# A change to a kernel

A Trainium2 kernel in raw Bass. Each change is traced through the code before it is run; then its result is given, and at the end why.

## The inputs

From the reference program:

~~~python
kernel_name = 'mk_adj_resnorm_d2_adj_r2_86e014'
~~~

The reference program's inputs, by name, type and shape:

~~~text
x: float32 [16, 512, 256]
adj: int32 [16, 512, 512]
L0_gnn_attn_w: float32 [3, 512]
L0_gnn_attn_b: float32 [3]
L0_gnn_W1: float32 [3, 256, 1024]
L0_gnn_b1: float32 [3, 1024]
L0_gnn_W2: float32 [3, 1024, 256]
L0_gnn_b2: float32 [3, 256]
L0_gnn_g1: float32 [3, 256]
L0_gnn_beta1: float32 [3, 256]
L0_gnn_g2: float32 [3, 256]
L0_gnn_beta2: float32 [3, 256]
L1_gnn_W: float32 [256, 256]
L1_gnn_a: float32 [512, 1]
~~~

## The kernel

This version passes the check below.

~~~python
import concourse.bass as bass
from concourse import mybir
from contextlib import ExitStack
B, N, D, F = 16, 512, 256, 1024
FFN_LAYERS = 3
LAST = FFN_LAYERS
LAYERS = FFN_LAYERS + 1
P = 128
NT = N // P
DT = D // P
FT = F // P
EPS = 1e-5
SLOPE = 0.2
MASKED = 9e15
TOP = 16
STREAMS = LAYERS
ORDER = (2, 1, 0, 3)
ROUNDS = B + LAYERS - 1
SLOTS = ROUNDS * LAYERS
HIDDEN = 3
BODY = STREAMS * LAYERS
FIRST_STEP = -3
LOOP_FIRST = (LAYERS - 1) * LAYERS + 2
LOOP_COUNT = (SLOTS - LAYERS * (LAYERS - 1) - 2 - LOOP_FIRST) // BODY
def slot(j):
    if not 0 <= j < SLOTS:
        return None
    layer = ORDER[j % LAYERS]
    b = j // LAYERS - layer
    return (layer, b) if 0 <= b < B else None
def is_ffn(j):
    return slot(j) is not None and slot(j)[0] < FFN_LAYERS
def is_last(j):
    return slot(j) is not None and slot(j)[0] == LAST
def is_skip(j):
    return slot(j) is not None and slot(j)[0] == FFN_LAYERS - 1
def is_first(j):
    return slot(j) is not None and slot(j)[0] == 0
def is_any(j):
    return slot(j) is not None
def before(kind, j):
    return sum(1 for m in range(max(0, min(j, SLOTS))) if kind(m))
def hidden(k, f):
    return (FT * before(is_ffn, k) + f) % HIDDEN
def dots_at(k):
    return (2, 3) if is_last(k + 1) else (5, 6) if is_last(k) else (3, 6)
def scores_at(k):
    return 4 if is_last(k + 1) else 6
class Step:
    def __init__(self, k, turn=None):
        self.k, self.turn = k, turn
    def count(self, kind, j, per, extra=0):
        c = per * before(kind, j) + extra
        if self.turn is None:
            return c
        return self.turn * (per * (before(kind, LOOP_FIRST + BODY) - before(kind, LOOP_FIRST))) + c
    def batch(self, j):
        b = slot(j)[1]
        return b if self.turn is None else self.turn * STREAMS + b
def run_steps(engine, step):
    for k in range(FIRST_STEP, LOOP_FIRST):
        step(Step(k))
    with engine.Fori(0, LOOP_COUNT) as turn:
        for k in range(LOOP_FIRST, LOOP_FIRST + BODY):
            step(Step(k, turn))
    for k in range(LOOP_FIRST + LOOP_COUNT * BODY, SLOTS + 1):
        step(Step(k))
def gnn_kernel(nc, x, adj, attn_w, attn_b, W1, b1, W2, b2, g1, beta1, g2, beta2, W, a, out):
    f32, f32r, bf16, i32 = (mybir.dt.float32, mybir.dt.float32r, mybir.dt.bfloat16, mybir.dt.int32)
    ALU = mybir.AluOpType
    ACT = mybir.ActivationFunctionType
    x_v = x.rearrange("b (t p) d -> b p t d", p=P)
    out_v = out.rearrange("b (t p) d -> b p t d", p=P)
    adj_v = adj.rearrange("b (t p) j -> b p t j", p=P)
    ctx = ExitStack()
    with ctx:
        def sb(name, shape, dt=f32):
            return ctx.enter_context(nc.sbuf_tensor(name, shape, dt))
        def bank(name):
            return ctx.enter_context(nc.psum_tensor(name, [P, 512], f32))
        def sem(name):
            return ctx.enter_context(nc.semaphore(name))
        w1h = sb("w1h", [P, FFN_LAYERS, DT, F], f32r)
        w1l = sb("w1l", [P, FFN_LAYERS, DT, F], f32r)
        w2h = sb("w2h", [P, FFN_LAYERS, FT, D], f32r)
        w2l = sb("w2l", [P, FFN_LAYERS, FT, D], f32r)
        wg = sb("wg", [P, DT, D])
        attn_b_w = sb("attn_b_w", [P, FFN_LAYERS, 2, D])
        a_b = sb("a_b", [P, 2, D])
        b2_b = sb("b2_b", [P, FFN_LAYERS, D])
        g1_b = sb("g1_b", [P, FFN_LAYERS, D])
        beta1_b = sb("beta1_b", [P, FFN_LAYERS, D])
        g2_b = sb("g2_b", [P, FFN_LAYERS, D])
        beta2_b = sb("beta2_b", [P, FFN_LAYERS, D])
        attn_bias = sb("attn_bias", [P, FFN_LAYERS])
        b1_col = sb("b1_col", [P, FFN_LAYERS * FT])
        ident = sb("ident", [P, P])
        minus_half = sb("minus_half", [P, NT])
        waited = sb("waited", [P, NT])
        feat = [sb(f"feat{q}", [P, NT, D]) for q in range(STREAMS)]
        mask = [sb(f"mask{q}", [P, NT, N], bf16) for q in range(STREAMS)]
        wh = sb("wh", [P, NT, D])
        prob = [sb(f"prob{i}", [P, NT, N]) for i in range(2)]
        small = sb("small", [P, N])
        hid = [sb(f"hid{i}", [P, NT, D]) for i in range(2)]
        hTh = sb("hTh", [P, DT, N], f32r)
        hTl = sb("hTl", [P, DT, N], f32r)
        gf = sb("gf", [P, 2, N])
        gh = sb("gh", [P, HIDDEN, N], f32r)
        gl = sb("gl", [P, 2, N], f32r)
        dot = sb("dot", [P, 2, 2, NT])
        source = sb("source", [P, 2, NT])
        carrier = sb("carrier", [P, 3, NT])
        low = sb("low", [P, 2, NT])
        den = sb("den", [P, 2, NT])
        rden = sb("rden", [P, NT])
        top = sb("top", [P, 2, TOP])
        stats = {n: sb(f"stats_{n}", [P, NT, 6]) for n in ("att", "fin", "ffn", "skip")}
        mom = {n: sb(f"mom_{n}", [P, NT, 2]) for n in ("att", "fin", "ffn", "skip")}
        veps = {n: sb(f"veps_{n}", [P, NT]) for n in ("att", "fin", "ffn", "skip")}
        rstd = {n: sb(f"rstd_{n}", [P, NT]) for n in ("att", "fin", "ffn", "skip")}
        tb = [bank(f"tb{i}") for i in range(2)]
        fb = [bank(f"fb{i}") for i in range(2)]
        yb = [bank(f"yb{i}") for i in range(2)]
        ab = [bank(f"ab{i}") for i in range(2)]
        sj = tb[0]
        consts_loaded = sem("consts_loaded")
        ident_ready = sem("ident_ready")
        weights_in = [sem(f"weights_in{i}") for i in range(2)]
        weights_hi = sem("weights_hi")
        weights_lo = sem("weights_lo")
        x_loaded = sem("x_loaded")
        adj_loaded = sem("adj_loaded")
        diag_loaded = sem("diag_loaded")
        skip_added = sem("skip_added")
        stored = sem("stored")
        hT_out = sem("hT_out")
        pT_out = sem("pT_out")
        agg_out = sem("agg_out")
        last_pT_out = sem("last_pT_out")
        last_agg_out = sem("last_agg_out")
        sj_out = sem("sj_out")
        up_out = sem("up_out")
        down_out = sem("down_out")
        xT_out = sem("xT_out")
        wh_out = sem("wh_out")
        hTh_done = sem("hTh_done")
        pT_copied = sem("pT_copied")
        last_pT_copied = sem("last_pT_copied")
        small_done = sem("small_done")
        relu_done = sem("relu_done")
        exp_done = sem("exp_done")
        gelu_done = sem("gelu_done")
        xT_copied = sem("xT_copied")
        wh_copied = sem("wh_copied")
        elu_exp = sem("elu_exp")
        hTl_done = sem("hTl_done")
        gl_done = sem("gl_done")
        dots_done = sem("dots_done")
        masked_done = sem("masked_done")
        cut_done = sem("cut_done")
        elu_in = sem("elu_in")
        ab_read = sem("ab_read")
        last_ab_read = sem("last_ab_read")
        att_var = sem("att_var")
        att_norm = sem("att_norm")
        fin_sum = sem("fin_sum")
        fin_var = sem("fin_var")
        fin_norm = sem("fin_norm")
        ffn_sum = sem("ffn_sum")
        ffn_var = sem("ffn_var")
        ffn_norm = sem("ffn_norm")
        skip_var = sem("skip_var")
        skip_norm = sem("skip_norm")
        mask_made = sem("mask_made")
        diag_made = sem("diag_made")
        score_made = sem("score_made")
        plus_b2 = sem("plus_b2")
        att_rstd = sem("att_rstd")
        fin_rstd = sem("fin_rstd")
        ffn_rstd = sem("ffn_rstd")
        skip_rstd = sem("skip_rstd")
        def stream(j):
            return slot(j)[1] % STREAMS
        chunks = []
        for l in range(FFN_LAYERS):
            for d in range(DT):
                chunks.append((W1[l].rearrange("(d p) n -> p d n", p=P)[:, d, :],
                               w1h[:, l, d, :], w1l[:, l, d, :]))
            for h in range(2):
                rows = slice(h * FT // 2, (h + 1) * FT // 2)
                chunks.append((W2[l].rearrange("(f p) n -> p f n", p=P)[:, rows, :],
                               w2h[:, l, rows, :].rearrange("p f n -> p (f n)"),
                               w2l[:, l, rows, :].rearrange("p f n -> p (f n)")))
        def staged(c):
            return feat[2 + c % 2][:, :, :].rearrange("p t d -> p (t d)")
        def chunks_at(k):
            return range(4 * k + 4, 4 * k + 8) if k in (0, 1) else ()
        def load_views():
            yield wg[:, :, :], W.rearrange("(d p) n -> p d n", p=P)
            yield attn_b_w[:, :, :, :].rearrange("p l s d -> p (l s d)"), attn_w.rearrange("l d -> (l d)")
            yield a_b[:, :, :].rearrange("p s d -> p (s d)"), a.rearrange("d o -> (d o)")
            for dst, src in ((b2_b, b2), (g1_b, g1), (beta1_b, beta1), (g2_b, g2), (beta2_b, beta2)):
                yield dst[:, :, :].rearrange("p l d -> p (l d)"), src.rearrange("l d -> (l d)")
            yield attn_bias[:, :], attn_b
        N_CONSTS = 10
        block = ctx.enter_context(nc.Block())
        @block.sync
        def _(sp):
            for n, (dst, src) in enumerate(load_views()):
                if n:
                    src = src.partition_broadcast(P)
                sp.dma_start(dst, src).then_inc(consts_loaded, 16)
            with nc.allow_non_contiguous_dma(reason="one small load of a bias, turned"):
                sp.dma_start(b1_col[:, :], b1.rearrange("l (f p) -> p (l f)", p=P)).then_inc(consts_loaded, 16)
            def load_chunk(c):
                src, dst = chunks[c][0], staged(c)
                if c >= 2:
                    sp.wait_ge(weights_lo, c - 1)
                if len(src.shape) == 3:
                    dst = dst.rearrange("p (f n) -> p f n", n=D)
                sp.dma_start(dst, src).then_inc(weights_in[c % 2], 16)
            for c in range(4):
                load_chunk(c)
            def step(s):
                k = s.k
                j = k + 3
                if is_first(j):
                    if is_last(k):
                        sp.wait_ge(fin_sum, s.count(is_last, k + 1, 1))
                    elif before(is_first, j):
                        sp.wait_ge(dots_done, s.count(is_any, j - 3, 1))
                    sp.dma_start(feat[stream(j)][:, :, :], x_v[s.batch(j)]).then_inc(x_loaded, 16)
                if k == FIRST_STEP + 2:
                    for c in range(4, len(chunks)):
                        load_chunk(c)
                if is_last(k - 1):
                    sp.wait_ge(fin_norm, s.count(is_last, k, 1))
                    sp.dma_start(out_v[s.batch(k - 1)], wh[:, :, :]).then_inc(stored, 16)
            run_steps(sp, step)
            sp.wait_ge(stored, 16 * B)
        @block.gpsimd
        def _(pool):
            g = nc.gpsimd
            g.memset(ident[:, :], 0.0).then_inc(ident_ready, 1)
            g.memset(minus_half[:, :], -0.5).then_inc(ident_ready, 1)
            pool.wait_ge(ident_ready, 2)
            g.affine_select(out=ident[:, :], in_=ident[:, :], compare_op=ALU.not_equal, fill=1.0,
                            base=0, pattern=[[-1, P]], channel_multiplier=1).then_inc(ident_ready, 1)
            pool.wait_ge(ident_ready, 3)
            pool.wait_ge(consts_loaded, 16 * N_CONSTS)
            def power(kind):
                return g.tensor_tensor(rstd[kind][:, :], veps[kind][:, :], minus_half[:, :], ALU.pow)
            def may_wait():
                g.tensor_tensor(waited[:, :], minus_half[:, :], minus_half[:, :], ALU.mult)
                pool.drain()
            def load_adjacency(s, j):
                if is_first(j):
                    if before(is_any, j - 2):
                        pool.wait_ge(masked_done, s.count(is_any, j - 2, NT))
                        may_wait()
                    g.dma_start(mask[stream(j)][:, :, :], adj_v[s.batch(j)]).then_inc(adj_loaded, 16)
                if is_last(j):
                    pool.wait_ge(masked_done, s.count(is_any, j - 6, NT))
                    may_wait()
                    for t in range(NT):
                        cols = slice(t * P, (t + 1) * P)
                        g.dma_start(mask[stream(j)][:, t, cols], adj_v[s.batch(j)][:, t, cols])\
                         .then_inc(diag_loaded, 16)
            def masks(s, j, t):
                if is_first(j):
                    if t == 0:
                        pool.wait_ge(adj_loaded, s.count(is_first, j + 1, 16))
                        may_wait()
                    tile = mask[stream(j)][:, t, :]
                    g.tensor_scalar(tile, tile, 0.0, -MASKED, ALU.is_le, ALU.mult)
                    pool.drain()
                    diag = mask[stream(j)][:, t, t * P:(t + 1) * P]
                    g.affine_select(out=diag, in_=diag, compare_op=ALU.not_equal, fill=0.0, base=0,
                                    pattern=[[-1, P]], channel_multiplier=1).then_inc(mask_made, 1)
                if is_last(j):
                    if t == 0:
                        pool.wait_ge(diag_loaded, s.count(is_last, j + 1, 16 * NT))
                        may_wait()
                    diag = mask[stream(j)][:, t, t * P:(t + 1) * P]
                    g.tensor_scalar(diag, diag, 0.0, -MASKED, ALU.is_le, ALU.mult).then_inc(diag_made, 1)
            def score_sum(s, j, t):
                pool.wait_ge(relu_done, s.count(is_any, j, NT, t + 1))
                p = prob[j % 2][:, t, :]
                g.tensor_tensor(p, p, small[:, :], ALU.add).then_inc(score_made, 1)
            def step(s):
                k = s.k
                if is_ffn(k):
                    l = slot(k)[0]
                    pool.wait_ge(hT_out, s.count(is_ffn, k + 1, DT))
                    h = hid[k % 2][:, :, :]
                    bias = b2_b[:, l:l + 1, :].to_broadcast([P, NT, D])
                    g.tensor_tensor(h, h, bias, ALU.add).then_inc(plus_b2, 1)
                if is_skip(k - 2):
                    pool.wait_ge(skip_var, s.count(is_skip, k - 1, 1))
                    power("skip").then_inc(skip_rstd, 1)
                if is_ffn(k - 1):
                    pool.wait_ge(ffn_var, s.count(is_ffn, k, 1))
                    power("ffn").then_inc(ffn_rstd, 1)
                load_adjacency(s, k + 4)
                if is_skip(k - 1):
                    pool.wait_ge(ffn_norm, s.count(is_ffn, k, 1))
                    may_wait()
                    g.dma_start(feat[stream(k - 1)][:, :, :], x_v[s.batch(k - 1)], accum_op=ALU.add)\
                     .then_inc(skip_added, 16)
                for t in range(NT):
                    masks(s, k + 2, t)
                if is_ffn(k + 1):
                    pool.wait_ge(att_var, s.count(is_ffn, k + 2, 1))
                    power("att").then_inc(att_rstd, 1)
                if is_last(k - 1):
                    pool.wait_ge(fin_var, s.count(is_last, k, 1))
                    power("fin").then_inc(fin_rstd, 1)
                if is_any(k + 2):
                    for t in range(NT):
                        score_sum(s, k + 2, t)
            run_steps(pool, step)
        @block.scalar
        def _(act):
            ac = nc.scalar
            def split_high(c):
                act.wait_ge(weights_in[c % 2], 16 * (c // 2 + 1))
                ac.activation(chunks[c][1], staged(c), ACT.Copy).then_inc(weights_hi, 1)
            for c in range(4):
                split_high(c)
            act.wait_ge(consts_loaded, 16 * N_CONSTS)
            def exponentials(s, j, t):
                act.wait_ge(masked_done, s.count(is_any, j, NT, t + 1))
                p = prob[j % 2][:, t, :]
                ac.activation(p, p, ACT.Exp, bias=low[:, j % 2, t:t + 1], scale=-1.0,
                              accum_out=den[:, j % 2, t:t + 1]).then_inc(exp_done, 1)
            def copy_pT(s, j, t):
                if is_last(j):
                    turned, copied, kind = last_pT_out, last_pT_copied, is_last
                else:
                    turned, copied, kind = pT_out, pT_copied, is_ffn
                act.wait_ge(turned, s.count(kind, j, NT, t + 1))
                ac.activation(prob[j % 2][:, t, :], tb[t % 2][:, :], ACT.Copy).then_inc(copied, 1)
            def source_scores(s, j, t):
                if t == 0:
                    act.wait_ge(sj_out, s.count(is_any, j + 1, 1))
                    if before(is_any, j):
                        act.wait_ge(score_made, s.count(is_any, j, NT))
                    ac.activation(small[:, :], sj[:, :], ACT.Copy, scale=SLOPE).then_inc(small_done, 1)
                    act.wait_ge(small_done, s.count(is_any, j + 1, 1))
                    if is_last(j - 2):
                        act.wait_ge(last_agg_out, s.count(is_last, j - 1, NT))
                ac.activation(prob[j % 2][:, t, :], small[:, :], ACT.Relu, bias=source[:, j % 2, t:t + 1],
                              scale=(1.0 - SLOPE) / SLOPE).then_inc(relu_done, 1)
            def step(s):
                k = s.k
                for f in range(FT):
                    if is_ffn(k):
                        l = slot(k)[0]
                        act.wait_ge(up_out, s.count(is_ffn, k, FT, f + 1))
                        if f >= HIDDEN or before(is_ffn, k):
                            act.wait_ge(down_out, s.count(is_ffn, k, FT, f + 1 - HIDDEN))
                        if f >= 2 or before(is_ffn, k):
                            act.wait_ge(gl_done, s.count(is_ffn, k, FT, f - 1))
                        if f == 0 and is_last(k - 1):
                            act.wait_ge(cut_done, s.count(is_last, k, NT))
                        b, i = b1_col[:, l * FT + f:l * FT + f + 1], hidden(k, f)
                        ac.activation(gh[:, i, :], fb[f % 2][:, :], ACT.Gelu, bias=b)
                        ac.activation(gf[:, f % 2, :], fb[f % 2][:, :], ACT.Gelu, bias=b).then_inc(gelu_done, 1)
                    if f == 0 and is_any(k + 1) and not is_last(k):
                        for t in range(NT):
                            source_scores(s, k + 1, t)
                    if is_any(k + 1) and f == 1 and not is_last(k):
                        for t in range(NT):
                            exponentials(s, k + 1, t)
                    j = k + 2
                    if f == 0 and is_last(j):
                        for d in range(DT):
                            act.wait_ge(xT_out, s.count(is_last, j, DT, d + 1))
                            ac.activation(prob[j % 2][:, d, :], tb[d][:, :], ACT.Copy).then_inc(xT_copied, 1)
                    if f == 1 and is_last(j):
                        if before(is_last, j):
                            act.wait_ge(stored, s.count(is_last, j, 16))
                        for h in range(2):
                            act.wait_ge(wh_out, s.count(is_last, j, 2, h + 1))
                            rows = wh[:, 2 * h:2 * h + 2, :].rearrange("p t d -> p (t d)")
                            ac.activation(rows, ab[h][:, :], ACT.Copy).then_inc(wh_copied, 1)
                    if is_ffn(k + 1):
                        if f == 1:
                            copy_pT(s, k + 1, 0)
                            copy_pT(s, k + 1, 1)
                        if f == (1 if is_last(k) else 2):
                            copy_pT(s, k + 1, 2)
                            copy_pT(s, k + 1, 3)
                        if f == 6:
                            for d in range(DT):
                                act.wait_ge(hT_out, s.count(is_ffn, k + 1, DT, d + 1))
                                ac.activation(hTh[:, d, :], tb[d][:, :], ACT.Copy).then_inc(hTh_done, 1)
                    if is_last(k - 1) and f == 1:
                        act.wait_ge(elu_in, s.count(is_last, k, 1))
                        ac.activation(wh[:, :, :], wh[:, :, :], ACT.Exp).then_inc(elu_exp, 1)
                    if is_last(k) and 2 <= f <= 5:
                        copy_pT(s, k, f - 2)
                    if is_last(k + 1):
                        if is_any(k + 2) and f in (5, 6):
                            source_scores(s, k + 2, 2 * f - 10)
                            source_scores(s, k + 2, 2 * f - 9)
                if is_last(k + 1):
                    if is_any(k + 2):
                        for t in range(NT):
                            exponentials(s, k + 2, t)
                for c in chunks_at(k):
                    split_high(c)
            run_steps(act, step)
        @block.vector
        def _(dve):
            v = nc.vector
            def split_low(c):
                dve.wait_ge(weights_hi, c + 1)
                v.tensor_tensor(chunks[c][2], staged(c), chunks[c][1].bitcast(f32), ALU.subtract)\
                 .then_inc(weights_lo, 1)
            for c in range(4):
                split_low(c)
            dve.wait_ge(consts_loaded, 16 * N_CONSTS)
            def moments(kind, rows, done):
                dve.drain()
                for t in range(NT):
                    v.bn_aggr(mom[kind][:, t, :], stats[kind][:, t, :])
                dve.drain()
                v.tensor_scalar(veps[kind][:, :], mom[kind][:, :, 1], EPS, None, ALU.add).then_inc(done, 1)
            def variance(kind, rows, done):
                dve.drain()
                for t in range(NT):
                    v.bn_stats(stats[kind][:, t, :], rows[:, t, :])
                moments(kind, rows, done)
            def centre(kind, rows, dst, gamma):
                for t in range(NT):
                    v.scalar_tensor_tensor(out=dst[:, t, :], in0=rows[:, t, :], scalar=mom[kind][:, t, 0:1],
                                           in1=gamma, op0=ALU.subtract, op1=ALU.mult)
                dve.drain()
            def scale(kind, rows, dst, beta, done):
                for t in range(NT):
                    last = v.scalar_tensor_tensor(out=dst[:, t, :], in0=rows[:, t, :], scalar=rstd[kind][:, t:t + 1],
                                                  in1=beta, op0=ALU.mult, op1=ALU.add)
                last.then_inc(done, 1)
            def normalise(kind, rows, dst, done):
                for t in range(NT):
                    last = v.tensor_scalar(dst[:, t, :], rows[:, t, :], mom[kind][:, t, 0:1],
                                           rstd[kind][:, t:t + 1], ALU.subtract, ALU.mult)
                last.then_inc(done, 1)
            def cut(s, j, t):
                p, rest = prob[j % 2][:, t, :], ab[1][:, :] if t < 3 else gf[:, 0, :]
                dve.wait_ge(exp_done, s.count(is_any, j, NT, t + 1))
                v.tensor_copy(carrier[:, 0, t:t + 1], minus_half[:, t:t + 1])
                v.max(top[:, t % 2, 0:8], p)
                dve.drain()
                v.match_replace(rest, top[:, t % 2, 0:8], p, -1.0)
                dve.drain()
                v.max(top[:, t % 2, 8:16], rest)
                dve.drain()
                v.scalar_tensor_tensor(out=p, in0=p, scalar=top[:, t % 2, TOP - 1:TOP], in1=p,
                                       op0=ALU.is_ge, op1=ALU.mult).then_inc(cut_done, 1)
            def masked_scores(s, j, t):
                dve.wait_ge(score_made, s.count(is_any, j, NT, t + 1))
                if t == 0:
                    dve.wait_ge(mask_made, s.count(is_first, j + 1, NT))
                    if before(is_last, j + 1):
                        dve.wait_ge(diag_made, s.count(is_last, j + 1, NT))
                v.tensor_copy(carrier[:, 1, t:t + 1], minus_half[:, t:t + 1])
                p = prob[j % 2][:, t, :]
                v.tensor_tensor_reduce(out=p, in0=p, in1=mask[stream(j)][:, t, :], scale=-1.0, scalar=3e38, op0=ALU.add,
                                       op1=ALU.min, accum_out=low[:, j % 2, t:t + 1]).then_inc(masked_done, 1)
            def dots(s, j, n):
                l = slot(j)[0]
                if l == LAST:
                    rows, vec = wh, a_b[:, n, :]
                    dve.wait_ge(wh_copied, s.count(is_last, j + 1, 2))
                else:
                    rows, vec = feat[stream(j)], attn_b_w[:, l, n, :]
                    if l == 0:
                        dve.wait_ge(x_loaded, s.count(is_first, j + 1, 16))
                for t in range(NT):
                    if is_last(j - 2):
                        products = hid[j % 2][:, t, :]
                    else:
                        products = prob[j % 2][:, 2 * n + t // 2, t % 2 * D:(t % 2 + 1) * D]
                    v.tensor_tensor_reduce(out=products, in0=rows[:, t, :], in1=vec, scale=1.0, scalar=0.0, op0=ALU.mult,
                                           op1=ALU.add, accum_out=dot[:, j % 2, n, t:t + 1])
                if n == 1 or is_last(j - 2):
                    dve.drain()
                if n == 1:
                    bias = 0.0 if l == LAST else attn_bias[:, l:l + 1]
                    v.tensor_scalar(source[:, j % 2, :], dot[:, j % 2, 0, :], bias, 1.0 - SLOPE,
                                    ALU.add, ALU.mult).then_inc(dots_done, 1)
            def attended(s, j, h):
                q, rows = stream(j), hid[j % 2]
                if h == 0:
                    dve.drain()
                    dve.wait_ge(exp_done, s.count(is_any, j + 1, NT))
                    v.reciprocal(rden[:, :], den[:, j % 2, :])
                    dve.drain()
                if is_last(j):
                    dve.wait_ge(last_agg_out, s.count(is_last, j, NT, 2 * h + 2))
                else:
                    dve.wait_ge(agg_out, s.count(is_ffn, j, NT, 2 * h + 2))
                for t in (2 * h, 2 * h + 1):
                    got = ab[h][:, (t % 2) * D:(t % 2 + 1) * D]
                    if is_last(j):
                        last = v.tensor_scalar(rows[:, t, :], got, rden[:, t:t + 1], None, ALU.mult)
                    else:
                        last = v.scalar_tensor_tensor(out=rows[:, t, :], in0=got, scalar=rden[:, t:t + 1],
                                                      in1=feat[q][:, t, :], op0=ALU.mult, op1=ALU.add)
                last.then_inc(last_ab_read if is_last(j) else ab_read, 1)
                if not is_last(j):
                    dve.drain()
                    for t in (2 * h, 2 * h + 1):
                        v.bn_stats(stats["att"][:, t, :], rows[:, t, :])
            def step(s):
                k = s.k
                for f in range(FT):
                    if is_ffn(k):
                        dve.wait_ge(gelu_done, s.count(is_ffn, k, FT, f + 1))
                        if f >= 2 or before(is_ffn, k):
                            dve.wait_ge(down_out, s.count(is_ffn, k, FT, f - 1))
                        high = gh[:, hidden(k, f), :].bitcast(f32)
                        v.tensor_tensor(gl[:, f % 2, :], gf[:, f % 2, :], high, ALU.subtract)\
                         .then_inc(gl_done, 1)
                    if is_any(k + 1) and f == 1 and not is_last(k):
                        for t in range(NT):
                            masked_scores(s, k + 1, t)
                    if f == 0:
                        if is_ffn(k - 1):
                            h = hid[(k - 1) % 2]
                            dve.wait_ge(down_out, s.count(is_ffn, k, FT))
                            dve.wait_ge(plus_b2, s.count(is_ffn, k, 1))
                            for i in range(2):
                                rows = h[:, 2 * i:2 * i + 2, :].rearrange("p t d -> p (t d)")
                                v.tensor_tensor(rows, yb[i][:, :], rows, ALU.add).then_inc(ffn_sum, 1)
                    if f == 1:
                        if is_ffn(k - 1):
                            variance("ffn", hid[(k - 1) % 2], ffn_var)
                        if is_last(k):
                            cut(s, k, 3)
                    if f == 2 and is_ffn(k - 1):
                        centre("ffn", hid[(k - 1) % 2], feat[stream(k - 1)], g2_b[:, slot(k - 1)[0], :])
                    if f == 2 and is_last(k) and is_ffn(k + 1):
                        attended(s, k + 1, 0)
                    if f == 3 and is_last(k) and is_ffn(k + 1):
                        h = hid[(k + 1) % 2]
                        attended(s, k + 1, 1)
                        moments("att", h, att_var)
                        centre("att", h, h, g1_b[:, slot(k + 1)[0], :])
                    if f == (4 if is_last(k) else 2) and is_ffn(k - 1):
                        dve.wait_ge(ffn_rstd, s.count(is_ffn, k, 1))
                        rows = feat[stream(k - 1)]
                        scale("ffn", rows, rows, beta2_b[:, slot(k - 1)[0], :], ffn_norm)
                        dve.drain()
                    if is_ffn(k + 1):
                        l, h = slot(k + 1)[0], hid[(k + 1) % 2]
                        if f == 3 and not is_last(k):
                            attended(s, k + 1, 0)
                        if f == 4 and not is_last(k):
                            attended(s, k + 1, 1)
                            moments("att", h, att_var)
                            centre("att", h, h, g1_b[:, l, :])
                        if f == 5:
                            dve.wait_ge(att_rstd, s.count(is_ffn, k + 2, 1))
                            scale("att", h, h, beta1_b[:, l, :], att_norm)
                        if f == 6:
                            for d in range(DT):
                                dve.wait_ge(hTh_done, s.count(is_ffn, k + 1, DT, d + 1))
                                v.tensor_tensor(hTl[:, d, :], tb[d][:, :], hTh[:, d, :].bitcast(f32), ALU.subtract)\
                                 .then_inc(hTl_done, 1)
                    if is_any(k + 2) and f in dots_at(k):
                        dots(s, k + 2, dots_at(k).index(f))
                    if is_last(k + 1):
                        if f in (4, 5):
                            cut(s, k + 1, f - 4)
                        if f == 7:
                            if is_any(k + 2):
                                for t in range(NT):
                                    masked_scores(s, k + 2, t)
                            cut(s, k + 1, 2)
                    if f == 7 and is_skip(k - 1):
                        q = stream(k - 1)
                        dve.wait_ge(skip_added, s.count(is_skip, k, 16))
                        v.tensor_copy(carrier[:, 2, :], minus_half[:, :])
                        variance("skip", feat[q], skip_var)
                    if f == 6 and is_last(k):
                        attended(s, k, 0)
                        attended(s, k, 1)
                        dve.drain()
                        v.tensor_scalar(wh[:, :, :], hid[k % 2][:, :, :], 0.0, None, ALU.min).then_inc(elu_in, 1)
                    if is_last(k - 1):
                        if f == 2:
                            dve.wait_ge(elu_exp, s.count(is_last, k, 1))
                            v.scalar_tensor_tensor(out=wh[:, :, :], in0=wh[:, :, :], scalar=-1.0,
                                                   in1=feat[stream(k - 1)][:, :, :], op0=ALU.add, op1=ALU.add)
                            dve.drain()
                            v.scalar_tensor_tensor(out=wh[:, :, :], in0=hid[(k - 1) % 2][:, :, :], scalar=0.0,
                                                   in1=wh[:, :, :], op0=ALU.max, op1=ALU.add).then_inc(fin_sum, 1)
                            variance("fin", wh, fin_var)
                        if f == 7:
                            dve.wait_ge(fin_rstd, s.count(is_last, k, 1))
                            normalise("fin", wh, wh, fin_norm)
                    if f == 7 and is_skip(k - 3):
                        q = stream(k - 3)
                        dve.wait_ge(skip_rstd, s.count(is_skip, k - 2, 1))
                        normalise("skip", feat[q], feat[q], skip_norm)
                for c in chunks_at(k):
                    split_low(c)
            run_steps(dve, step)
        @block.tensor
        def _(pe):
            te = nc.tensor
            pe.wait_ge(ident_ready, 3)
            pe.wait_ge(consts_loaded, 16 * N_CONSTS)
            def transpose4(dst, tiles):
                for n, tile in enumerate(tiles):
                    last = te.transpose(dst[:, n * P:(n + 1) * P], tile, ident[:, :])
                return last
            def targets(s, j):
                pe.wait_ge(dots_done, s.count(is_any, j + 1, 1))
                if is_ffn(j - 1):
                    pe.wait_ge(hTh_done, s.count(is_ffn, j - 1, DT, 1))
                    pe.wait_ge(hTl_done, s.count(is_ffn, j - 1, DT, 1))
                transpose4(sj, [dot[:, j % 2, 1, t:t + 1].to_broadcast([P, P]) for t in range(NT)])\
                    .then_inc(sj_out, 1)
            def turn(s, j, t):
                if is_last(j):
                    pe.wait_ge(cut_done, s.count(is_last, j, NT, t + 1))
                    if t >= 2:
                        pe.wait_ge(last_pT_copied, s.count(is_last, j, NT, t - 1))
                else:
                    pe.wait_ge(exp_done, s.count(is_any, j, NT, t + 1))
                    if t >= 2:
                        pe.wait_ge(pT_copied, s.count(is_ffn, j, NT, t - 1))
                transpose4(tb[t % 2], [prob[j % 2][:, t, i * P:(i + 1) * P] for i in range(NT)])\
                    .then_inc(last_pT_out if is_last(j) else pT_out, 1)
            def aggregate(s, j, t):
                if is_last(j):
                    x_rows, done = wh, last_agg_out
                    if t % 2 == 0 and is_ffn(j + 1):
                        pe.wait_ge(ab_read, s.count(is_ffn, j + 1, 2, t // 2 + 1))
                    pe.wait_ge(last_pT_copied, s.count(is_last, j, NT, t + 1))
                else:
                    x_rows, done = feat[stream(j)], agg_out
                    if t % 2 == 0:
                        if before(is_ffn, j):
                            pe.wait_ge(ab_read, s.count(is_ffn, j, 2))
                        if is_last(j - 2):
                            pe.wait_ge(last_ab_read, s.count(is_last, j, 2))
                        if is_last(j - 1):
                            pe.wait_ge(cut_done, s.count(is_last, j - 1, NT, 3))
                        if is_last(j + 1):
                            pe.wait_ge(wh_copied, s.count(is_last, j + 2, 2))
                    pe.wait_ge(pT_copied, s.count(is_ffn, j, NT, t + 1))
                for i in range(NT):
                    last = te.matmul(ab[t // 2][:, (t % 2) * D:(t % 2 + 1) * D],
                                     prob[j % 2][:, t, i * P:(i + 1) * P], x_rows[:, i, :],
                                     start=(i == 0), stop=(i == NT - 1))
                last.then_inc(done, 1)
            def up(s, k, f):
                l, b = slot(k)
                if b == 0 and f == 0 and s.turn is None:
                    pe.wait_ge(weights_lo, 4 * l + 4)
                if f >= 2 or before(is_ffn, k):
                    pe.wait_ge(gelu_done, s.count(is_ffn, k, FT, f - 1))
                cols = slice(f * P, (f + 1) * P)
                for n, (w, h) in enumerate([(w1h, hTh), (w1l, hTh), (w1h, hTl)]):
                    for d in range(DT):
                        if f == 0 and n != 1:
                            pe.wait_ge((hTh_done, None, hTl_done)[n], s.count(is_ffn, k, DT, d + 1))
                        last = te.matmul(fb[f % 2][:, :], w[:, l, d, cols], h[:, d, :],
                                         start=(n == 0 and d == 0), stop=(n == 2 and d == DT - 1))
                last.then_inc(up_out, 1)
            def down(s, k, f):
                l = slot(k)[0]
                pe.wait_ge(gl_done, s.count(is_ffn, k, FT, f + 1))
                for t in range(NT):
                    if f == 0 and t % 2 == 0 and before(is_ffn, k):
                        pe.wait_ge(ffn_sum, s.count(is_ffn, k, 2, t // 2 - 1))
                    rows = yb[t // 2][:, (t % 2) * D:(t % 2 + 1) * D]
                    for n, (g, w) in enumerate([(gh, w2h), (gh, w2l), (gl, w2h)]):
                        i = hidden(k, f) if g is gh else f % 2
                        last = te.matmul(rows, g[:, i, t * P:(t + 1) * P], w[:, l, f, :],
                                         start=(f == 0 and n == 0 and t % 2 == 0),
                                         stop=(f == FT - 1 and n == 2), skip_group_check=True)
                last.then_inc(down_out, 1)
            def turn_features(s, j):
                q = stream(j)
                pe.wait_ge(skip_norm, s.count(is_skip, j - 3, 1))
                pe.wait_ge(small_done, s.count(is_any, j, 1))
                for d in range(DT):
                    transpose4(tb[d], [feat[q][:, t, d * P:(d + 1) * P] for t in range(NT)]).then_inc(xT_out, 1)
            def features(s, j):
                pe.wait_ge(ab_read, s.count(is_ffn, j - 1, 2))
                for d in range(DT):
                    pe.wait_ge(xT_copied, s.count(is_last, j, DT, d + 1))
                for t in range(NT):
                    for d in range(DT):
                        last = te.matmul(ab[t // 2][:, (t % 2) * D:(t % 2 + 1) * D],
                                         prob[j % 2][:, d, t * P:(t + 1) * P], wg[:, d, :],
                                         start=(d == 0), stop=(d == DT - 1))
                    if t % 2:
                        last.then_inc(wh_out, 1)
            def step(s):
                k = s.k
                for f in range(FT):
                    if is_ffn(k + 1) and not is_last(k):
                        if f == 2:
                            turn(s, k + 1, 2)
                        if f == 3:
                            aggregate(s, k + 1, 2)
                            aggregate(s, k + 1, 3)
                    if is_ffn(k):
                        if f + 2 < FT:
                            up(s, k, f + 2)
                        down(s, k, f)
                    if f == 0 and is_last(k + 2):
                        turn_features(s, k + 2)
                    if f == 1 and is_last(k + 2):
                        features(s, k + 2)
                    if is_ffn(k + 1):
                        if f == 1:
                            turn(s, k + 1, 0)
                            turn(s, k + 1, 1)
                        if is_last(k):
                            if f == 1:
                                turn(s, k + 1, 2)
                                aggregate(s, k + 1, 0)
                                turn(s, k + 1, 3)
                                for t in range(1, NT):
                                    aggregate(s, k + 1, t)
                        else:
                            if f == 2:
                                turn(s, k + 1, 3)
                            if f in (1, 2):
                                aggregate(s, k + 1, f - 1)
                    if is_last(k):
                        if 2 <= f <= 5:
                            turn(s, k, f - 2)
                        if 4 <= f <= 5:
                            aggregate(s, k, f - 4)
                    if is_ffn(k + 1):
                        if f == 5:
                            if is_last(k):
                                pe.wait_ge(last_pT_copied, s.count(is_last, k + 1, NT))
                            pe.wait_ge(att_norm, s.count(is_ffn, k + 2, 1))
                            h = hid[(k + 1) % 2]
                            for d in range(DT):
                                transpose4(tb[d], [h[:, t, d * P:(d + 1) * P] for t in range(NT)]).then_inc(hT_out, 1)
                    if f == 5 and is_last(k):
                        aggregate(s, k, 2)
                        aggregate(s, k, 3)
                    if is_ffn(k + 1):
                        if f == 6:
                            up(s, k + 1, 0)
                        if f == 7:
                            up(s, k + 1, 1)
                    if f == scores_at(k) and is_any(k + 2):
                        targets(s, k + 2)
            run_steps(pe, step)
_INS = ["x", "adj", "L0_gnn_attn_w", "L0_gnn_attn_b", "L0_gnn_W1", "L0_gnn_b1", "L0_gnn_W2", "L0_gnn_b2",
        "L0_gnn_g1", "L0_gnn_beta1", "L0_gnn_g2", "L0_gnn_beta2", "L1_gnn_W", "L1_gnn_a"]
_OUT = (B, N, D)
def kernel(**inputs):
    import numpy as np
    import concourse.bacc as bacc
    from concourse import mybir as mb
    from concourse.bass_utils import run_bass_kernel_spmd
    nc = bacc.Bacc("TRN2", target_bir_lowering=False, num_devices=1)
    arrays, args = {}, []
    for name in _INS:
        v = np.ascontiguousarray(inputs[name])
        arrays[f"in_{name}"] = v
        args.append(nc.dram_tensor(f"in_{name}", v.shape, mb.dt.from_np(v.dtype), kind="ExternalInput").ap())
    args.append(nc.dram_tensor("out_0", _OUT, mb.dt.float32, kind="ExternalOutput").ap())
    gnn_kernel(nc, *args)
    r = run_bass_kernel_spmd(nc, [arrays], core_ids=[0])
    return r.results[0]["out_0"]
~~~

## The check

Each version is built for the chip and then run in the instruction-level simulator with its race detector on. The run must end, and the outputs must be finite and agree with the reference within bounds. A version can fail by a data race, a semaphore race, a deadlock, NaN or inf, wrong values, a read of memory that it has not written, or a refusal by the build. The simulator fills memory that was never written with NaN and refuses most reads of bytes that still belong to an earlier tile.

## Change 1, to the kernel above

~~~diff
--- before.py
+++ after.py
@@ -38,6 +38,8 @@
     return slot(j) is not None and slot(j)[0] == 0
 def is_any(j):
     return slot(j) is not None
+def on_pool(j):
+    return is_skip(j) or is_first(j)
 def before(kind, j):
     return sum(1 for m in range(max(0, min(j, SLOTS))) if kind(m))
 def hidden(k, f):
@@ -169,7 +171,6 @@
         fin_norm = sem("fin_norm")
         ffn_sum = sem("ffn_sum")
         ffn_var = sem("ffn_var")
-        ffn_norm = sem("ffn_norm")
         skip_var = sem("skip_var")
         skip_norm = sem("skip_norm")
         mask_made = sem("mask_made")
@@ -180,6 +181,7 @@
         fin_rstd = sem("fin_rstd")
         ffn_rstd = sem("ffn_rstd")
         skip_rstd = sem("skip_rstd")
+        pool_norm = sem("pool_norm")
         def stream(j):
             return slot(j)[1] % STREAMS
         chunks = []
@@ -267,6 +269,10 @@
                         cols = slice(t * P, (t + 1) * P)
                         g.dma_start(mask[stream(j)][:, t, cols], adj_v[s.batch(j)][:, t, cols])\
                          .then_inc(diag_loaded, 16)
+            def finish_norm(j):
+                rows = feat[stream(j)][:, :, :]
+                beta = beta2_b[:, slot(j)[0]:slot(j)[0] + 1, :].to_broadcast([P, NT, D])
+                g.tensor_tensor(rows, rows, beta, ALU.add).then_inc(pool_norm, 1)
             def masks(s, j, t):
                 if is_first(j):
                     if t == 0:
@@ -302,20 +308,39 @@
                 if is_ffn(k - 1):
                     pool.wait_ge(ffn_var, s.count(is_ffn, k, 1))
                     power("ffn").then_inc(ffn_rstd, 1)
-                load_adjacency(s, k + 4)
-                if is_skip(k - 1):
-                    pool.wait_ge(ffn_norm, s.count(is_ffn, k, 1))
-                    may_wait()
-                    g.dma_start(feat[stream(k - 1)][:, :, :], x_v[s.batch(k - 1)], accum_op=ALU.add)\
-                     .then_inc(skip_added, 16)
-                for t in range(NT):
-                    masks(s, k + 2, t)
+                if is_first(k + 4):
+                    load_adjacency(s, k + 4)
+                if on_pool(k - 1):
+                    l, rows = slot(k - 1)[0], feat[stream(k - 1)][:, :, :]
+                    pool.drain()
+                    for t in range(NT):
+                        g.tensor_scalar(rows[:, t, :], rows[:, t, :], mom["ffn"][:, t, 0:1],
+                                        rstd["ffn"][:, t:t + 1], ALU.subtract, ALU.mult)
+                    pool.drain()
+                    g.tensor_tensor(rows, rows, g2_b[:, l:l + 1, :].to_broadcast([P, NT, D]), ALU.mult)
+                    pool.drain()
+                    if not is_last(k):
+                        finish_norm(k - 1)
+                    if is_skip(k - 1):
+                        pool.wait_ge(pool_norm, s.count(on_pool, k, 1))
+                        may_wait()
+                        g.dma_start(rows, x_v[s.batch(k - 1)], accum_op=ALU.add).then_inc(skip_added, 16)
+                if is_first(k + 2):
+                    for t in range(NT):
+                        masks(s, k + 2, t)
                 if is_ffn(k + 1):
                     pool.wait_ge(att_var, s.count(is_ffn, k + 2, 1))
                     power("att").then_inc(att_rstd, 1)
+                if is_first(k - 1) and is_last(k):
+                    finish_norm(k - 1)
                 if is_last(k - 1):
                     pool.wait_ge(fin_var, s.count(is_last, k, 1))
                     power("fin").then_inc(fin_rstd, 1)
+                if is_last(k + 4):
+                    load_adjacency(s, k + 4)
+                if is_last(k + 2):
+                    for t in range(NT):
+                        masks(s, k + 2, t)
                 if is_any(k + 2):
                     for t in range(NT):
                         score_sum(s, k + 2, t)
@@ -433,16 +458,16 @@
                 for t in range(NT):
                     v.bn_stats(stats[kind][:, t, :], rows[:, t, :])
                 moments(kind, rows, done)
-            def centre(kind, rows, dst, gamma):
+            def centre(kind, rows, gamma):
                 for t in range(NT):
-                    v.scalar_tensor_tensor(out=dst[:, t, :], in0=rows[:, t, :], scalar=mom[kind][:, t, 0:1],
+                    v.scalar_tensor_tensor(out=rows[:, t, :], in0=rows[:, t, :], scalar=mom[kind][:, t, 0:1],
                                            in1=gamma, op0=ALU.subtract, op1=ALU.mult)
                 dve.drain()
-            def scale(kind, rows, dst, beta, done):
+            def scale(kind, rows, beta):
                 for t in range(NT):
-                    last = v.scalar_tensor_tensor(out=dst[:, t, :], in0=rows[:, t, :], scalar=rstd[kind][:, t:t + 1],
+                    last = v.scalar_tensor_tensor(out=rows[:, t, :], in0=rows[:, t, :], scalar=rstd[kind][:, t:t + 1],
                                                   in1=beta, op0=ALU.mult, op1=ALU.add)
-                last.then_inc(done, 1)
+                return last
             def normalise(kind, rows, dst, done):
                 for t in range(NT):
                     last = v.tensor_scalar(dst[:, t, :], rows[:, t, :], mom[kind][:, t, 0:1],
@@ -477,6 +502,8 @@
                     dve.wait_ge(wh_copied, s.count(is_last, j + 1, 2))
                 else:
                     rows, vec = feat[stream(j)], attn_b_w[:, l, n, :]
+                    if on_pool(j - 3) and l == 1:
+                        dve.wait_ge(pool_norm, s.count(on_pool, j - 2, 1))
                     if l == 0:
                         dve.wait_ge(x_loaded, s.count(is_first, j + 1, 16))
                 for t in range(NT):
@@ -530,31 +557,31 @@
                             masked_scores(s, k + 1, t)
                     if f == 0:
                         if is_ffn(k - 1):
-                            h = hid[(k - 1) % 2]
+                            h, x_new = hid[(k - 1) % 2], feat[stream(k - 1)]
                             dve.wait_ge(down_out, s.count(is_ffn, k, FT))
                             dve.wait_ge(plus_b2, s.count(is_ffn, k, 1))
                             for i in range(2):
-                                rows = h[:, 2 * i:2 * i + 2, :].rearrange("p t d -> p (t d)")
-                                v.tensor_tensor(rows, yb[i][:, :], rows, ALU.add).then_inc(ffn_sum, 1)
+                                rows, dst = (part[:, 2 * i:2 * i + 2, :].rearrange("p t d -> p (t d)")
+                                             for part in (h, x_new))
+                                v.tensor_tensor(dst, yb[i][:, :], rows, ALU.add).then_inc(ffn_sum, 1)
                     if f == 1:
                         if is_ffn(k - 1):
-                            variance("ffn", hid[(k - 1) % 2], ffn_var)
+                            variance("ffn", feat[stream(k - 1)], ffn_var)
                         if is_last(k):
                             cut(s, k, 3)
-                    if f == 2 and is_ffn(k - 1):
-                        centre("ffn", hid[(k - 1) % 2], feat[stream(k - 1)], g2_b[:, slot(k - 1)[0], :])
+                    if f == 2 and is_ffn(k - 1) and not on_pool(k - 1):
+                        l, rows = slot(k - 1)[0], feat[stream(k - 1)]
+                        centre("ffn", rows, g2_b[:, l, :])
+                        dve.wait_ge(ffn_rstd, s.count(is_ffn, k, 1))
+                        scale("ffn", rows, beta2_b[:, l, :])
+                        dve.drain()
                     if f == 2 and is_last(k) and is_ffn(k + 1):
                         attended(s, k + 1, 0)
                     if f == 3 and is_last(k) and is_ffn(k + 1):
                         h = hid[(k + 1) % 2]
                         attended(s, k + 1, 1)
                         moments("att", h, att_var)
-                        centre("att", h, h, g1_b[:, slot(k + 1)[0], :])
-                    if f == (4 if is_last(k) else 2) and is_ffn(k - 1):
-                        dve.wait_ge(ffn_rstd, s.count(is_ffn, k, 1))
-                        rows = feat[stream(k - 1)]
-                        scale("ffn", rows, rows, beta2_b[:, slot(k - 1)[0], :], ffn_norm)
-                        dve.drain()
+                        centre("att", h, g1_b[:, slot(k + 1)[0], :])
                     if is_ffn(k + 1):
                         l, h = slot(k + 1)[0], hid[(k + 1) % 2]
                         if f == 3 and not is_last(k):
@@ -562,10 +589,10 @@
                         if f == 4 and not is_last(k):
                             attended(s, k + 1, 1)
                             moments("att", h, att_var)
-                            centre("att", h, h, g1_b[:, l, :])
+                            centre("att", h, g1_b[:, l, :])
                         if f == 5:
                             dve.wait_ge(att_rstd, s.count(is_ffn, k + 2, 1))
-                            scale("att", h, h, beta1_b[:, l, :], att_norm)
+                            scale("att", h, beta1_b[:, l, :]).then_inc(att_norm, 1)
                         if f == 6:
                             for d in range(DT):
                                 dve.wait_ge(hTh_done, s.count(is_ffn, k + 1, DT, d + 1))
~~~

### Trace

1. The diff, in order.
 - `on_pool(j)`: skip (layer 2) or first (layer 0) slots.
 - Semaphore `ffn_norm` goes, `pool_norm` comes.
 - `finish_norm(j)` on GpSimd: adds `beta2_b` to `feat[stream(j)]`, increments `pool_norm`.
 - GpSimd `step`: adjacency loads and masks split by kind, the last-layer ones moved down; centre, scale and gamma of `feat` added; the accumulating DMA now waits on `pool_norm`.
 - `centre`/`scale` become in place, and `scale` returns its instruction.
 - `dots` for layer 1 waits on `pool_norm`.
 - VectorE f==0 writes yb + hid into `feat[stream(k-1)]`, f==1 takes its variance, f==2 normalises only slots not `on_pool`; the "att" calls are adapted.

2. Slot map. ORDER=(2,1,0,3), so batch b has layer 0 at slot 4b+2, layer 1 at 4b+5, layer 2 at 4b+8, last at 4b+15. SLOTS=76, LOOP_FIRST=14, LOOP_COUNT=3, so the loop covers 14..61. First slots are valid for 2..62 and skip slots for 8..68, so every body of 16 has 8 `on_pool` slots, and `turn*8` is exact.

3. Is `pool_norm` incremented exactly once per slot? For skip, k-1=4b+8 and k=4b+9 is never last, so `if not is_last(k): finish_norm(k-1)` fires. For first, k=4b+3: at k=3, 7, 11 the last slot is empty and the same line fires; from k=15 the later `if is_first(k - 1) and is_last(k)` fires. These are exclusive, and both lie within step k. At k=3 the count is 1, at k=7 it is 2, at k=9 (skip slot 8) it is 3. The waits `s.count(on_pool, k, 1)` and, with j=k+2, `s.count(on_pool, j - 2, 1)` ask for exactly these. One engine increments in order. Counts agree.

4. Early overwrite of `feat`: f==0 now writes it where f==2 did. Who still reads the old rows of slot k-1? The residual in `attended(k-1)` is VectorE's own, in step k-2. PE's `aggregate(k-1)` runs in step k-2, ahead of `down(k-1)`. VectorE first waits `down_out, s.count(is_ffn, k, FT)`, and the Trainium skill page on TensorE states that MATMULs complete in program order. The other live batches have other streams; batch b+4 is loaded only after `fin_sum` of batch b's last slot. The weight staging in feat[2] and feat[3] ends by step 1, while batch 2 first appears at slot 10. That write is covered.

5. VectorE data flow. The two f==0 adds write feat; `variance` opens with `dve.drain()`, then bn_stats, drain, bn_aggr, drain, veps with `ffn_var`. For layer 1 (k=4b+6), centre runs after those drains, drains itself, waits `ffn_rstd`, scales and drains. Next `dots` of slot 4b+8 is in this step, at f 2 earliest since `dots_at` gives (2,3) before a last slot; its code stands below the scale. Fine.

6. GpSimd data flow. `pool.wait_ge(ffn_var...)` orders feat and mom writes and the bn_stats reads. `power("ffn")`, then `pool.drain()`, then four `tensor_scalar`, drain, gamma, drain, beta. Each stage is separated. The delayed beta at k=15 follows the gamma drain as well. Its operands are SBUF fp32: `[P,1]` scalars `mom[:, t, 0:1]` and `rstd[:, t:t+1]`, and the broadcast shape already used by `plus_b2`. No PSUM operand is involved. The formula (x-mean)*rstd*g2+beta2 is unchanged.

7. Could VectorE overwrite mom or veps while GpSimd reads them, now that it skips `ffn_rstd` on these slots?
 - First slot, k=4b+3: slot 4b+3 is never FFN, so the next ffn variance is at step 4b+5 or, for b=0, step 6. `dots` of slot 4b+5 in step 4b+3 has waited `pool_norm`, which follows the mom readers and drains.
 - Skip slot, k=4b+9: the next variance is at step 4b+10. In step 4b+9 at f==7 VectorE waits `skip_added`, whose DMA follows `pool_norm`. At the tail, k=65: slot 66 is empty, so no `att_rstd` is waited, yet `is_skip(64)` still gives the `skip_added` wait before step 66.
 - Layer 1: VectorE waits `ffn_rstd` itself.
 GpSimd rewrites rstd in step 4b+7 only after that step's `ffn_var`, later than VectorE's use in 4b+6. All three close.

8. Readers of the new feat from a first slot. VectorE `dots` of slot 4b+5 waits `pool_norm`; `attended` follows on the same engine. PE's `aggregate` has no such wait, but PE ran `targets` first, with `dots_done` through slot j, and that follows the wait. For a skip slot the DMA waits `pool_norm` and has `may_wait()`; VectorE waits `skip_added` before the skip variance, and PE waits `skip_norm`. Visibility holds.

9. Does the delayed beta deadlock? k=15: GpSimd takes `ffn_var` (VectorE f==1), normalises, then `att_var` of slot 16 (VectorE f==3), gives `att_rstd`, then beta. VectorE needs `att_rstd` at f==5 and `pool_norm` at f==5, `dots_at` being (5,6). No cycle. At k=7, `dots` at f==3 needs `pool_norm`; GpSimd needs only `ffn_var` from f==1, and its step 6 ended on relu of slot 8, which ScalarE makes at step 7 f==0 from step 6 targets. Clear. At k=9 `skip_added` is wanted at f==7, while `ffn_var` came at f==1.

10. Moved adjacency work. Last-slot loads in step j-4 wait `masked_done` through slot j-7, layer 2 of the same batch. The diagonal masks in step j-2 (k%4==1) follow `att_rstd`, still ahead of `score_sum(k+2)`, and `masked_scores(j)` waits `diag_made`. First loads and masks keep their place before the att wait, with mask stream reuse held by `masked_done` through slot j-3. `power("fin")` is in k%4==0 steps, which have no moved last-slot work. Ordering is preserved.

11. hid and yb. For an FFN slot k-1, hid[(k-1)%2] is now read only at f==0 in step k and rewritten later on VectorE, behind the drains in `variance`; `plus_b2` precedes. yb is released by `ffn_sum`, two increments as before. All `ffn_norm` uses are gone; every `centre` and `scale` call matches its new signature, with `att_norm` on the returned last instruction.

12. Forecast: no fault is found. The riskiest new access is GpSimd's read of `mom["ffn"]` against the next bn_aggr; it is closed by `dve.wait_ge(pool_norm, s.count(on_pool, j - 2, 1))` for first slots and by the `skip_added` wait for skip slots. A pass is expected.

Verdict before the run: it passes the check (chance of passing: 88 in 100).

### Result

The version passed the check.

## Why change 1 passed

A near version deadlocked:

~~~text
DeadlockException: Deadlock detected!
simulate(): machine quiescent with 41 timeline(s) still parked — deadlock:
  core 0 I-1629: parked on SemWait { wait: SyncWait { sync_type: semaphore, id: 111, ant_name: Some("hT_out"), wait_mode: sem_ge_imm, wait_value: Some(7), wait_reg: None }, receive_overhead_ns: 8 }
  core 0 I-288: parked on SemWait { wait: SyncWait { sync_type: semaphore, id: 139, ant_name: Some("att_var"), wait_mode: sem_ge_imm, wait_value: Some(4), wait_reg: None }, receive_overhead_ns: 35 }
[cut]
~~~

From that version to this one:

~~~diff
--- before.py
+++ after.py
@@ -320,6 +320,7 @@
                     g.tensor_tensor(rows, rows, g2_b[:, l:l + 1, :].to_broadcast([P, NT, D]), ALU.mult)
                     pool.drain()
+                    if not is_last(k):
+                        finish_norm(k - 1)
                     if is_skip(k - 1):
-                        finish_norm(k - 1)
                         pool.wait_ge(pool_norm, s.count(on_pool, k, 1))
                         may_wait()
@@ -331,5 +332,5 @@
                     pool.wait_ge(att_var, s.count(is_ffn, k + 2, 1))
                     power("att").then_inc(att_rstd, 1)
-                if is_first(k - 1):
+                if is_first(k - 1) and is_last(k):
                     finish_norm(k - 1)
                 if is_last(k - 1):
~~~

The easiest place to break is where GpSimd makes the delayed `finish_norm(k - 1)` relative to its `att_var` wait. VectorE's `dots` of a layer-1 slot waits for `pool_norm` in program order, so any step whose `dots` comes before its `att_var` increment needs that beta first.

At k=7 slot 7 is empty, so `dots_at` gives (3, 6). VectorE waits for `pool_norm` >= 2 at f==3 and makes `att_var` of slot 8 only at f==4. The line `if not is_last(k): finish_norm(k - 1)` stands ahead of GpSimd's `att_var` wait, so the beta goes out first. At k=15 slot 15 is last: `att_var` comes at f==3 and `dots` at (5, 6), so the later beta is safe.

The near version put every first slot's beta behind the `att_var` wait. Its message shows a wait for `att_var` at 4, which is slot 8, since FFN slots 2, 5, 6 and 8 precede 9. `hT_out` at 7 is 3*2+1, slot 8's first transpose, starved behind it. The VectorE side of the cycle is not in the printed part and is read from the code. Step 3 escaped because slot 4 is empty and GpSimd makes no `att_var` wait there. The deciding rule, in-order waits on two engines forming a cycle, comes from the code.

On a chip. No chip run of this version is shown, and a pass in the simulator leaves that open.

The trace in hindsight. The forecast was right. Step 9 decided it: it separated k=15, where `att_var` comes at f==3 before the `dots` at f==5, from k=7, where "dots at f==3 needs `pool_norm`; GpSimd needs only `ffn_var` from f==1". That is the distinction the near version lost. Step 3 supports it with the exclusive conditions and counts of 1, 2 and 3 at k=3, 7 and 9. Step 12 ranked the `mom["ffn"]` reuse above this ordering, though step 9's was the one a near version broke. The pass settles, for the simulator, the doubts on `mom`, the early `feat` write and the moved mask work. No step rested on left-out lines.

To carry over. When work that another engine waits for is moved past a wait in an in-order stream, compare the two engines' order in each kind of step, including steps whose slot is empty. Here the last-slot steps tolerate the late beta and the step with an empty slot 7 does not.
